# A change to a kernel

A Trainium2 kernel in raw Bass. Each change is traced through the code before it is run; then its result is given, and at the end why.

## The inputs

From the reference program:

~~~python
kernel_name = 'mk_xattn_ffn_d1_seqx_r8_3e4707'
~~~

The reference program's inputs, by name, type and shape:

~~~text
x: float32 [32, 64, 512]
ctx_4096: float32 [32, 64, 512]
pos_BxS2: int32 [32, 64]
mask_BxSxS2_ik0: int32 [32, 64, 64]
L0_xattn_Wq: float32 [512, 4096]
L0_xattn_Wk: float32 [512, 1024]
L0_xattn_Wv: float32 [512, 1024]
L0_xattn_Wo: float32 [4096, 512]
L0_ffn_weight: float32 [512, 512]
L0_ffn_bias: float32 [512]
L0_ffn_gate_w: float32 [8, 512]
L0_ffn_in_channel_scale: float32 [8, 512]
L0_ffn_out_channel_scale: float32 [8, 512]
~~~

## The kernel

This version passes the check below. Parts that the changes do not touch are left out, as marked.

~~~python
import concourse.bass as bass
from concourse import mybir
from contextlib import ExitStack
F32 = mybir.dt.float32
F32R = mybir.dt.float32r
I32 = mybir.dt.int32
ALU = mybir.AluOpType
ACT = mybir.ActivationFunctionType
AX = mybir.AxisListType
def attention_ffn(nc, x, ctx_in, pos, mask, wq, wk, wv, wo, ffn_w, ffn_bias, gate_w, in_scale, out_scale,
                  rope, out):
    B, S, E = x.shape
    D = 128
    H, KVH = wq.shape[1] // D, wk.shape[1] // D
    HG = H // KVH
    NE = gate_w.shape[0]
    MAXPOS = rope.shape[0]
    P = 128
    EC = E // P
    QT = 4
    TILES = B * S // P
    PAIRS = TILES // QT
    BT = PAIRS * P
    SLOTS = QT * KVH
    KQ = 1 + HG
    PROJ = KQ + 1
    CH = PROJ + HG
# ... lines 28 to 30 left out
    SCALE = float(D) ** -0.5
# ... lines 32 to 34 left out
    PLACE = [STREAM.index(c) for c in range(CH)]
    assert CH % RING == 0 and PROJ % WRING == 0 and BT == 512 and 2 * S == P and KVH == TJ + PAIRS + 2
# ... lines 37 to 44 left out
    with stack:
        def sb(name, shape, dt=F32):
            return stack.enter_context(nc.sbuf_tensor(name, shape, dt))
        def sem(name):
            return stack.enter_context(nc.semaphore(name))
        xT_hi, xT_lo = (sb(n, [P, EC, 2 * BT], F32R) for n in ("xT_hi", "xT_lo"))
        cT_hi, cT_lo = (sb(n, [P, EC, 2 * BT], F32R) for n in ("cT_hi", "cT_lo"))
        acc = sb("acc", [P, 2 * PAIRS, E])
        cosT, sinT = sb("cosT", [P, 2 * BT]), sb("sinT", [P, 2 * BT])
        w_hi, w_lo = (sb(n, [P, WRING, EC, P], F32R) for n in ("w_hi", "w_lo"))
        wo_hi, wo_lo = (sb(n, [P, HG, E], F32R) for n in ("wo_hi", "wo_lo"))
        raw = sb("raw", [P, RING, E])
# ... lines 57 to 70 stand in the diff
        srec = sb("srec", [P, 2, 4])
        c_tile, x_tile, f_tile, fT = (sb(n, [P, E]) for n in ("c_tile", "x_tile", "f_tile", "fT"))
        rows = sb("rows", [P, 2 * P])
        pos_i = sb("pos_i", [P, TILES], I32)
        pos_f, pos_w = sb("pos_f", [P, TILES]), sb("pos_w", [P, TILES])
        pos_one, pos_first = sb("pos_one", [P, 1], I32), sb("pos_first", [P, PAIRS], I32)
        s_stat, s_mv = sb("s_stat", [P, PAIRS, 6]), sb("s_mv", [P, PAIRS, 2])
        s_var, s_rstd = sb("s_var", [P, PAIRS]), sb("s_rstd", [P, PAIRS])
        half = sb("half", [P, PAIRS])
        x_stat, f_stat = sb("x_stat", [P, 6]), sb("f_stat", [P, 6])
        x_mv, f_mv = sb("x_mv", [P, 2]), sb("f_mv", [P, 2])
        x_var, f_var = sb("x_var", [P, 1]), sb("f_var", [P, 1])
        x_rstd, f_rstd = sb("x_rstd", [P, 1]), sb("f_rstd", [P, 1])
        gateT = sb("gateT", [P, EC, NE])
        sgnT = sb("sgnT", [P, EC, E], F32R)
        in_sc, out_sc = sb("in_sc", [P, E], F32R), sb("out_sc", [P, E], F32R)
        route, routeT = sb("route", [P, P]), sb("routeT", [P, P], F32R)
        rexp = sb("rexp", [P, NE])
        rmax, rsum, rrec = sb("rmax", [P, 1]), sb("rsum", [P, 1]), sb("rrec", [P, 1])
        bias_b = sb("bias_b", [P, E])
        y = sb("y", [P, E])
# ... lines 92 to 98 stand in the diff
        C_BANK, X_BANK = [aux, sc_ps, tr_ps, o_ps[0]], [chunk[0], chunk[2], o_ps[1], aux]
        ROWS_BANK, SGN_BANK, GATE_BANK = [sc_ps, tr_ps], [sc_ps, tr_ps, o_ps[0], aux], o_ps[1]
        x_first = [x_tile, f_tile, fT, y]
        class FfnBuffers:
            def __init__(self, stat, mv, var, rstd, bank, tile, tile_T, route, routeT, rexp, rmax, rsum, rrec, xs_hi, xs_lo, y):
                self.stat, self.mv, self.var, self.rstd = stat, mv, var, rstd
                self.bank, self.tile, self.tile_T = bank, tile, tile_T
                self.route, self.routeT, self.rexp = route, routeT, rexp
                self.rmax, self.rsum, self.rrec = rmax, rsum, rrec
                self.xs_hi, self.xs_lo, self.y = xs_hi, xs_lo, y
        in_slot = FfnBuffers(f_stat[:, :], f_mv[:, :], f_var[:, :], f_rstd[:, :], aux[:, :], f_tile[:, :], fT[:, :], route[:, :], routeT[:, :], rexp[:, :],
# ... lines 110 to 117 stand in the diff
        PROJ_BANK = [1, 2, 0, 1, 2, 1]
        raw_in = [sem(f"raw_in{r}") for r in range(RING)]
        x_in, c_in, rows_in, mask_in, res_in = (sem(n) for n in ("x_in", "c_in", "rows_in", "mask_in", "res_in"))
        pos_in, gate_in, fw_in, sc_in, bias_in = (sem(n) for n in ("pos_in", "gate_in", "fw_in", "sc_in", "bias_in"))
        out_done = sem("out_done")
        c_first_in, x_first_in = ([sem(f"{n}{p}") for p in range(PAIRS)] for n in ("c_first_in", "x_first_in"))
        pos_first_ok, rows_first_in, route_ok = sem("pos_first_ok"), sem("rows_first_in"), sem("route_ok")
        waits_passed, ident_ok, zeros_ok, consts = (sem(n) for n in ("waits_passed", "ident_ok", "zeros_ok", "consts"))
        pos1, pos2, gate_tr, gate_ok = (sem(n) for n in ("pos1", "pos2", "gate_tr", "gate_ok"))
        fw_neg, fw_sgn, fw_tr, fw_ok, sc_hi, sc_lo = (sem(n) for n in ("fw_neg", "fw_sgn", "fw_tr", "fw_ok", "sc_hi", "sc_lo"))
# ... lines 128 to 137 stand in the diff
        x_tr, x_hi, x_lo, c_tr, c_hi, c_lo = (sem(n) for n in ("x_tr", "x_hi", "x_lo", "c_tr", "c_hi", "c_lo"))
        f_st1, f_st2, f_st3, f_st4, fn_ok = (sem(n) for n in ("f_st1", "f_st2", "f_st3", "f_st4", "fn_ok"))
        fn_tr, fn_T, lg_done, rm_ok, re_ok, rr_ok = (sem(n) for n in ("fn_tr", "fn_T", "lg_done", "rm_ok", "re_ok", "rr_ok"))
        rt_ok, rt_tr, rt_hi, rt_lo = (sem(n) for n in ("rt_ok", "rt_tr", "rt_hi", "rt_lo"))
        isc_done, xs_ok, xs_h, xs_l, osc_done, osc_ok = (sem(n) for n in ("isc_done", "xs_ok", "xs_h", "xs_l", "osc_done", "osc_ok"))
        f_done, biased, y_mul, y_ok = (sem(n) for n in ("f_done", "biased", "y_mul", "y_ok"))
        LAST_STEPS = 8
        block = stack.enter_context(nc.Block())
        class Slot:
            def __init__(self, q, g, ffn, intake):
                self.q, self.g = q, g
# ... lines 149 to 152 left out
                self.attn = n is None or 1 <= n <= SLOTS
                self.wo = n is None or n >= 2
                self.first_attn, self.first_proj = n == 1, n == 0
# ... lines 156 to 158 left out
                side = q % 2
                self.side = side
                self.wo_side = side if not isinstance(g, int) or g >= 2 else 1 - side
                self.new_mask = isinstance(g, int) and g == 0 and (n is None or 0 < n < SLOTS)
        def last_tile(p):
            return TILES - PAIRS + p, PAIRS + p, at_end[p]
        def run_slots(eng, slot, last_step):
            quarter(eng, slot, 0, False, True)
            with eng.Fori(1, QT - 1) as q:
                quarter(eng, slot, q, True, True)
            quarter(eng, slot, QT - 1, True, False)
# ... lines 170 to 176 stand in the diff
            slot(Slot(q, 0, False, False))
            slot(Slot(q, 1, False, False))
            with eng.Fori(TJ, TJ + PAIRS) as g:
                slot(Slot(q, g, has_ffn, has_intake))
            with eng.Fori(TJ + PAIRS, KVH) as g:
                slot(Slot(q, g, False, False))
        def jobs_of(s):
            i = s.g - TJ
            t = ((s.q + 1) * PAIRS + i, (1 - s.side) * PAIRS + i)
            f = ((s.q - 1) * PAIRS + i, (1 - s.side) * PAIRS + i)
            return t, f
        def one(tile):
            return slice(tile, tile + 1) if isinstance(tile, int) else bass.ds(tile, 1)
        def span(start, n):
            return slice(start, start + n) if isinstance(start, int) else bass.ds(start, n)
        def row(buffer, tile):
            return buffer[:, one(tile), :].rearrange("p a n -> p (a n)")
        def row_of(dram, t):
            return dram[bass.ds(t, 1)].rearrange("a p n -> (a p) n")
        def by_chunk(bank):
# ... lines 197 to 202 stand in the diff
        @block.sync
        def _(sp):
            def load_tile(t):
                sp.wait_ge(c_tr, t)
                sp.dma_start(c_tile[:, :], row_of(ctx_t, t)).then_inc(c_in, 16)
                sp.wait_ge(x_tr, t)
                sp.dma_start(x_tile[:, :], row_of(x_t, t)).then_inc(x_in, 16)
            def load_weights(s):
                for n in range(CH):
                    if s.first_proj and n == RING:
                        load_constants()
# ... lines 214 to 218 left out
                    if not (s.first_proj and n < RING):
                        sp.wait_ge(wsplit_lo, s.U * CH + n - RING + 1)
                    if c < PROJ:
                        src = (wk_c[:, :, bass.ts(grp, D)] if c == 0 else
                               wv_c[:, :, bass.ts(grp, D)] if c == PROJ - 1 else
                               wq_c[:, :, bass.ts(grp * HG + (c - 1), D)])
                        sp.dma_start(raw[:, r, :].rearrange("p (c n) -> p c n", n=P), src).then_inc(raw_in[r], 16)
                    else:
                        sp.dma_start(raw[:, r, :], wo[bass.ts(grp * HG + (c - PROJ), D), :]).then_inc(raw_in[r], 16)
            def load_mask(q):
                for h in range(2):
                    sp.dma_start(msk[h * S:(h + 1) * S, :, :].rearrange("s n (b t) -> s n b t", b=2),
                                 mask_t[bass.ds(q * PAIRS, PAIRS)].rearrange("n s b t -> s n b t")).then_inc(mask_in, 16)
            def load_constants():
                load_mask(0)
                sp.dma_start(fw, ffn_w.rearrange("(c p) n -> p c n", p=P)).then_inc(fw_in, 16)
                sp.wait_ge(zeros_ok, 4)
                sp.dma_start(gate_raw[0:NE, :], gate_w).then_inc(gate_in, 16)
                for k in range(3):
                    sp.dma_start(in_raw[32 * k:32 * k + NE, :], in_scale).then_inc(sc_in, 16)
                    sp.dma_start(out_raw[32 * k:32 * k + NE, :], out_scale).then_inc(sc_in, 16)
                sp.dma_start(bias_b[:, :], ffn_bias.rearrange("(a n) -> a n", a=1).to_broadcast([P, E])).then_inc(bias_in, 16)
            def slot(s):
# ... lines 242 to 250 left out
                if s.number == SLOTS:
                    for h in range(HG):
                        n = s.U * CH + h
                        sp.wait_ge(wsplit_lo, n - RING + 1)
                        sp.dma_start(raw[:, n % RING, :], wo[bass.ts((KVH - 1) * HG + h, D), :]).then_inc(raw_in[n % RING], 16)
# ... lines 256 to 258 left out
                sp.dma_start(c_first[:, p, :], row_of(ctx_t, p)).then_inc(c_first_in[p], 16)
            run_slots(sp, slot, lambda s, step, p: None)
        @block.gpsimd
        def _(pool):
            def gather_rows(dst, positions):
                return nc.gpsimd.indirect_dma_start(dst, None, rope, bass.IndirectOffsetOnAxis(ap=positions, axis=0))
            nc.gpsimd.memset(ident[:, :], 0.0).then_inc(ident_ok, 1)
            pool.wait_ge(ident_ok, 1)
            nc.gpsimd.affine_select(out=ident[:, :], in_=ident[:, :], compare_op=ALU.not_equal, fill=1.0,
                                    base=0, pattern=[[-1, P]], channel_multiplier=1).then_inc(ident_ok, 1)
            nc.gpsimd.memset(half[:, :], -0.5).then_inc(consts, 1)
# ... lines 270 to 276 stand in the diff
            nc.gpsimd.tensor_tensor(s_rstd[:, :], s_var[:, :], half[:, :], ALU.pow).then_inc(x_st4, PAIRS)
            def split_lo(s, n):
                c = STREAM[n] if s.proj else PROJ + n
                pool.wait_ge(wsplit_hi, s.U * CH + n + 1)
                if c < PROJ:
                    hi, lo = flat(w_hi[:, c % WRING, :, :]), flat(w_lo[:, c % WRING, :, :])
                else:
                    hi, lo = wo_hi[:, c - PROJ, :], wo_lo[:, c - PROJ, :]
                nc.gpsimd.tensor_tensor(lo, raw[:, n % RING, :], hi.bitcast(F32), ALU.subtract).then_inc(wsplit_lo, 1)
            def gather(t):
# ... lines 287 to 303 left out
            def slot(s):
                t, f = jobs_of(s) if s.ffn or s.intake else (None, None)
                if s.intake:
                    gather(t[0])
                    x_root(t[0])
                if s.ffn:
                    f_root(f[0], in_slot)
                if s.proj:
                    for n in range(3):
                        split_lo(s, n)
# ... lines 314 to 320 stand in the diff
                    nc.gpsimd.memset(scores[:, :, :], MASKED).then_inc(fill_ok, 1)
# ... lines 322 to 329 stand in the diff
                    pool.wait_ge(bias_in, 16)
                if s.new_mask:
                    wait_alone(pool, shifted, s.U * PAIRS)
                    nc.gpsimd.memset(scores[:, :, :], MASKED).then_inc(fill_ok, 1)
                if s.number == SLOTS:
                    for n in range(HG):
                        split_lo(s, n)
            def last_step(s, step, p):
                f, place, b = last_tile(p)
                if step == 0 and p == 0:
                    wait_alone(pool, roped, SLOTS * KQ)
                    nc.gpsimd.memset(swp[:, 0, :], 0.0).then_inc(route_ok, 1)
# ... lines 342 to 351 left out
        def _(act):
            def copy(dst, src):
                return nc.scalar.activation(dst, src, ACT.Copy)
            def split_hi(s, n):
                c = STREAM[n] if s.proj else PROJ + n
                r = n % RING
                act.wait_ge(raw_in[r], 16 * ((CH // RING) * s.U + n // RING + 1))
                if c < PROJ:
                    if not (s.first_proj and c < WRING):
                        act.wait_ge(proj_done, s.U * PROJ + c - WRING + 1)
                    hi = flat(w_hi[:, c % WRING, :, :])
                else:
                    if s.wo:
                        act.wait_ge(outproj_done, (s.U - 1) * PAIRS)
                    hi = wo_hi[:, c - PROJ, :]
                copy(hi, raw[:, r, :]).then_inc(wsplit_hi, 1)
            def v_in_rows(s):
# ... lines 369 to 385 stand in the diff
                    act.wait_ge(outproj_done, (s.U - 2) * PAIRS + p + 1)
                copy(oT_hi[:, p, :, :].rearrange("p h (b s) -> p b h s", b=2),
                     o_ps[p % 2][:, :].rearrange("p (b h s) -> p b h s", b=2, h=HG)).then_inc(o_hi, 1)
            def swap(s, j):
                bank = chunk[PROJ_BANK[j]]
                act.wait_ge(proj_done, s.U * PROJ + j + 1)
                if j >= 2:
                    act.wait_ge(roped, s.U * KQ + j - 1)
                elif not s.first_proj:
                    act.wait_ge(roped, s.U * KQ - j)
                b = swp[:, j % 2, :]
                copy(b[0:D // 2, :], bank[D // 2:D, :])
                copy(b[D // 2:D, :], bank[0:D // 2, :]).then_inc(swapped, 1)
            def v_out(s):
                act.wait_ge(proj_done, (s.U + 1) * PROJ)
                if s.first_proj:
                    act.wait_ge(sc_lo, 2)
                else:
                    act.wait_ge(v_tr, s.U)
                copy(vT[:, :], chunk[PROJ_BANK[PROJ - 1]][:, :]).then_inc(vT_ok, 1)
            def c_split(t, place):
                act.wait_ge(c_tr, t + 1)
                copy(cT_hi[:, :, span(place * P, P)], by_chunk(aux)).then_inc(c_hi, 1)
            def rope_tables(t, place):
                act.wait_ge(rows_tr, t + 1)
                copy(cosT[:, span(place * P, P)], aux[:, 0:P])
                copy(sinT[:, span(place * P, P)], aux[:, P:2 * P]).then_inc(rope_ok, 1)
            def x_split(t, place):
                act.wait_ge(x_tr, t + 1)
                copy(xT_hi[:, :, span(place * P, P)], by_chunk(aux)).then_inc(x_hi, 1)
            def f_transposed(f, b):
                act.wait_ge(fn_tr, f + 1)
                copy(b.tile_T, b.bank).then_inc(fn_T, 1)
            def router_exp(f, b):
                act.wait_ge(rm_ok, f + 1)
                nc.scalar.activation(b.rexp, b.bank[:, 0:NE], ACT.Exp, bias=b.rmax, accum_out=b.rsum).then_inc(re_ok, 1)
            def route_hi(f, b):
                act.wait_ge(rt_tr, f + 1)
                copy(b.routeT, b.bank[:, 0:P]).then_inc(rt_hi, 1)
            def xs_split(f, b):
                act.wait_ge(xs_ok, f + 1)
                copy(b.xs_hi, b.tile_T).then_inc(xs_h, 1)
            def out_scales(f, b):
# ... lines 429 to 431 left out
                copy(b.y, b.bank).then_inc(osc_ok, 1)
# ... lines 433 to 437 left out
            def slot(s):
                t, f = jobs_of(s) if s.ffn or s.intake else (None, None)
                if s.attn:
                    v_in_rows(s)
                if s.proj and not s.first_proj:
                    split_hi(s, 0)
                    split_hi(s, 1)
                if s.attn:
                    exp_pair(s, 0)
                if s.intake:
                    c_split(*t)
                if s.proj:
                    split_hi(s, 2)
                if s.attn:
                    exp_pair(s, 1)
# ... lines 453 to 464 stand in the diff
                    for n in range(HG):
                        split_hi(s, n)
                if s.ffn:
                    f_transposed(f[0], in_slot)
                if s.proj:
# ... lines 470 to 476 stand in the diff
                if s.proj:
                    split_hi(s, 4)
# ... lines 479 to 485 stand in the diff
                if s.proj:
                    split_hi(s, 6)
                    swap(s, 2)
                    split_hi(s, 7)
                if s.first_proj:
                    ffn_constants()
                if s.attn:
                    out_hi(s, 3)
                if s.ffn:
                    xs_split(f[0], in_slot)
# ... lines 496 to 513 left out
            def ffn_constants():
                act.wait_ge(gate_tr, 1)
                copy(gateT[:, :, :], by_chunk(GATE_BANK)[:, :, 0:NE]).then_inc(gate_ok, 1)
                act.wait_ge(sc_in, 16 * 6)
                copy(in_sc[:, :], in_raw[:, :]).then_inc(sc_hi, 1)
                copy(out_sc[:, :], out_raw).then_inc(sc_hi, 1)
                for c in range(EC):
                    act.wait_ge(fw_tr, c + 1)
                    copy(sgnT[:, c, :], SGN_BANK[c][:, :]).then_inc(fw_ok, 1)
            def first_quarter():
                for p in range(PAIRS):
                    act.wait_ge(c_tr, p + 1)
                    copy(cT_hi[:, :, bass.ts(p, P)], by_chunk(C_BANK[p])).then_inc(c_hi, 1)
                split_hi(first_slot, 0)
                for p in range(PAIRS):
                    act.wait_ge(x_tr, p + 1)
                    copy(xT_hi[:, :, bass.ts(p, P)], by_chunk(X_BANK[p])).then_inc(x_hi, 1)
                split_hi(first_slot, 1)
                for i in range(PAIRS // 2):
                    act.wait_ge(rows_tr, 2 * i + 2)
                    copy(cosT[:, bass.ts(i, 2 * P)], ROWS_BANK[i][:, 0:2 * P])
                    copy(sinT[:, bass.ts(i, 2 * P)], ROWS_BANK[i][:, 2 * P:4 * P]).then_inc(rope_ok, 2)
# ... lines 536 to 543 left out
        def _(dve):
            def lo_of(dst, src, hi):
                return nc.vector.tensor_tensor(dst, src, hi.bitcast(F32), ALU.subtract)
            def add_out(s, p):
                dve.wait_ge(outproj_done, (s.U - 2) * PAIRS + p + 1)
                a = row(acc, s.wo_side * PAIRS + p)
                nc.vector.tensor_tensor(a, chunk[OUT_BANK[p]][:, :], a, ALU.add).then_inc(added, 1)
            def soft_a(s, p):
# ... lines 552 to 562 left out
                sc = scores[:, p, :].rearrange("p (a t) -> p a t", t=S)
                nc.vector.tensor_reduce(mx, sc, AX.X, ALU.max).then_inc(maxed, 1)
                dve.wait_ge(maxed, n + 1)
                if not (s.first_attn and p < 2):
                    dve.wait_ge(probs_tr, n - 1)
                nc.vector.tensor_tensor(probs[:, p % 2, :, :, :].rearrange("p a b t -> p (a b) t"), sc,
                                        mx.unsqueeze(2).to_broadcast([P, 4, S]), ALU.subtract).then_inc(shifted, 1)
            def soft_b(s, p):
                n = (s.U - 1) * PAIRS + p
                e = probs[:, p % 2, :, :, :].rearrange("p a b t -> p (a b) t")
                dve.wait_ge(exped, n + 1)
                nc.vector.tensor_reduce(ssum[:, p % 2, :], e, AX.X, ALU.add).then_inc(summed, 1)
                dve.wait_ge(summed, n + 1)
                nc.vector.reciprocal(srec[:, p % 2, :], ssum[:, p % 2, :]).then_inc(recd, 1)
# ... lines 577 to 588 stand in the diff
                      o_ps[p % 2][:, :].rearrange("p (b h s) -> p b h s", b=2, h=HG),
                      oT_hi[:, p, :, :].rearrange("p h (b s) -> p b h s", b=2)).then_inc(o_lo, 1)
            def rotate(s, j):
# ... lines 592 to 610 stand in the diff
                dve.wait_ge(rows_tr, t)
                nc.vector.tensor_scalar(pos_one[:, :], pos_f[:, one(t)], 0.0, float(MAXPOS - 1), ALU.max, ALU.min).then_inc(pos_ok, 1)
            def tile_stats(src, stat, mv, var, st1, st2, st3, n):
                nc.vector.bn_stats(stat, src).then_inc(st1, 1)
                wait_alone(dve, st1, n + 1)
                nc.vector.bn_aggr(mv, stat).then_inc(st2, 1)
                dve.wait_ge(st2, n + 1)
                nc.vector.tensor_scalar(var, mv[:, 1:2], EPS, None, ALU.add).then_inc(st3, 1)
            def x_stats(t):
                dve.wait_ge(x_in, 16 * (t - PAIRS + 1))
                tile_stats(x_tile[:, :], x_stat[:, :], x_mv[:, :], x_var[:, :], x_st1, x_st2, x_st3, t)
            def x_norm(t):
                dve.wait_ge(x_st4, t + 1)
                nc.vector.tensor_scalar(x_tile[:, :], x_tile[:, :], x_mv[:, 0:1], x_rstd[:, :],
                                        ALU.subtract, ALU.mult).then_inc(xn_ok, 1)
            def c_lo_split(t, place):
                dve.wait_ge(c_hi, t + 1)
                lo_of(cT_lo[:, :, span(place * P, P)], by_chunk(aux), cT_hi[:, :, span(place * P, P)]).then_inc(c_lo, 1)
            def x_lo_split(t, place):
                dve.wait_ge(x_hi, t + 1)
                lo_of(xT_lo[:, :, span(place * P, P)], by_chunk(aux), xT_hi[:, :, span(place * P, P)]).then_inc(x_lo, 1)
            def f_stats(f, place, b):
                tile_stats(row(acc, place), b.stat, b.mv, b.var, f_st1, f_st2, f_st3, f)
            def f_norm(f, place, b):
                dve.wait_ge(f_st4, f + 1)
                nc.vector.tensor_scalar(b.tile, row(acc, place), b.mv[:, 0:1], b.rstd,
                                        ALU.subtract, ALU.mult).then_inc(fn_ok, 1)
            def router_max(f, b):
                dve.wait_ge(lg_done, f + 1)
                nc.vector.tensor_reduce(b.rmax, b.bank[:, 0:NE], AX.X, ALU.max, negate=True).then_inc(rm_ok, 1)
            def routing(f, b):
# ... lines 642 to 644 left out
                nc.vector.tensor_scalar(b.route[:, 0:96].rearrange("p (a n) -> p a n", n=32)[:, :, 0:NE],
                                        b.rexp.unsqueeze(1).to_broadcast([P, 3, NE]), b.rrec, None,
                                        ALU.mult).then_inc(rt_ok, 1)
            def route_lo(f, b):
                dve.wait_ge(rt_hi, f + 1)
                lo_of(b.routeT[64:96, :], b.bank[64:96, 0:P], b.routeT[64:96, :]).then_inc(rt_lo, 1)
            def scale_in(f, b):
                dve.wait_ge(isc_done, f + 1)
                nc.vector.tensor_tensor(b.tile_T, b.bank, b.tile_T, ALU.mult).then_inc(xs_ok, 1)
            def finish(f, b):
                dve.wait_ge(f_done, f + 1)
                dve.wait_ge(osc_ok, f + 1)
                nc.vector.tensor_tensor(b.y, b.bank, b.y, ALU.mult).then_inc(y_mul, 1)
            def slot(s):
                t, f = jobs_of(s) if s.ffn or s.intake else (None, None)
                if s.intake:
                    pick_positions(t[0])
                    x_stats(t[0])
                if s.ffn:
                    dve.wait_ge(added, s.q * KVH * PAIRS)
# ... lines 665 to 670 stand in the diff
                    soft_a(s, 0)
                if s.ffn:
                    f_norm(*f, in_slot)
                if s.intake:
                    c_lo_split(*t)
                if s.wo:
                    add_out(s, 1)
                if s.attn:
                    soft_b(s, 0)
                    soft_a(s, 1)
                if s.wo:
                    add_out(s, 2)
# ... lines 683 to 689 stand in the diff
                    add_out(s, 3)
# ... lines 691 to 700 stand in the diff
                    rotate(s, 0)
                if s.attn:
                    out_lo(s, 1)
                if s.ffn:
# ... lines 705 to 711 stand in the diff
                    out_lo(s, 2)
                if s.ffn:
                    route_lo(f[0], in_slot)
                if s.proj:
                    rotate(s, 2)
                if s.first_proj:
                    scales_lo()
                if s.ffn:
                    scale_in(f[0], in_slot)
                if s.attn:
                    out_lo(s, 3)
# ... lines 723 to 748 left out
            def first_positions():
# ... lines 750 to 752 left out
                nc.vector.tensor_scalar(pos_w[:, :], pos_f[:, :], 0.0, float(MAXPOS), ALU.is_lt, ALU.mult).then_inc(pos2, 1)
# ... lines 754 to 759 left out
            def first_quarter():
                for p in range(PAIRS):
# ... lines 762 to 764 left out
                    here = bass.ts(p, P)
                    lo_of(cT_lo[:, :, here], by_chunk(C_BANK[p]), cT_hi[:, :, here]).then_inc(c_lo, 1)
                for p in range(PAIRS):
                    dve.wait_ge(x_st1, p + 1)
                    nc.vector.bn_aggr(s_mv[:, p, :], s_stat[:, p, :]).then_inc(x_st2, 1)
                dve.wait_ge(x_st2, PAIRS)
                nc.vector.tensor_scalar(s_var[:, :].unsqueeze(2), s_mv[:, :, 1:2], EPS, None, ALU.add).then_inc(x_st3, PAIRS)
                dve.wait_ge(x_st4, PAIRS)
                for p in range(PAIRS):
                    nc.vector.tensor_scalar(x_first[p][:, :], acc[:, p, :], s_mv[:, p, 0:1], s_rstd[:, p:p + 1],
                                            ALU.subtract, ALU.mult).then_inc(xn_ok, 1)
                for p in range(PAIRS):
                    dve.wait_ge(x_hi, p + 1)
                    here = bass.ts(p, P)
                    lo_of(xT_lo[:, :, here], by_chunk(X_BANK[p]), xT_hi[:, :, here]).then_inc(x_lo, 1)
# ... lines 780 to 790 stand in the diff
                lo_of(in_sc[32:64, :], in_raw[32:64, :], in_sc[32:64, :]).then_inc(sc_lo, 1)
                lo_of(out_sc[32:64, :], out_raw[32:64, :], out_sc[32:64, :]).then_inc(sc_lo, 1)
            first_positions()
            first_quarter()
            run_slots(dve, slot, last_step)
        @block.tensor
        def _(pe):
            def transpose(dst, src):
                return nc.tensor.transpose(dst, src, ident[:, :])
            def transpose_tile(bank, src):
                for c in range(EC):
                    last = transpose(bank[:, bass.ts(c, P)], src[:, bass.ts(c, P)])
                return last
            def split_products(bank, operands):
                last, n = None, len(operands)
                for i, (a_hi, a_lo, b_hi, b_lo) in enumerate(operands):
                    nc.tensor.matmul(bank, a_hi, b_hi, start=i == 0, stop=False)
                    nc.tensor.matmul(bank, a_hi, b_lo, start=False, stop=False)
                    last = nc.tensor.matmul(bank, a_lo, b_hi, start=False, stop=i == n - 1)
                return last
            def out_proj(s, p):
# ... lines 812 to 816 left out
                elif p == 0:
                    pe.wait_ge(cos_done, (s.U - 1) * KQ + 3)
                elif p == 1:
                    pe.wait_ge(vT_ok, s.U)
                else:
                    pe.wait_ge(cos_done, (s.U - 1) * KQ + 5)
                if p == 0:
                    pe.wait_ge(wsplit_lo, SLOTS * CH + HG if s.after_last else s.U * CH)
                pe.wait_ge(o_lo, n + 1)
                split_products(chunk[OUT_BANK[p]][:, :],
                               [(oT_hi[:, p, h, :], oT_lo[:, p, h, :], wo_hi[:, h, :], wo_lo[:, h, :])
                                for h in range(HG)]).then_inc(outproj_done, 1)
# ... lines 829 to 836 stand in the diff
            def scores_of(s, p):
                n = (s.U - 1) * PAIRS + p
                pe.wait_ge(roped, s.U * KQ)
                if not (s.first_attn and p == 0):
                    pe.wait_ge(masked, n)
                for hp in range(HG // 2):
                    for b in range(2):
                        at = 2 * p + b
                        last = nc.tensor.matmul(sc_ps[:, bass.ts(2 * hp + b, S)], qT[:, hp, bass.ts(at, P)],
                                                kT[:, bass.ts(at, S)], start=True, stop=True)
                last.then_inc(scores_done, 1)
            def probs_T(s, p):
                n = (s.U - 1) * PAIRS + p
                pe.wait_ge(probs_ok, n + 1)
# ... lines 851 to 869 stand in the diff
                if j < 3 and s.wo:
                    pe.wait_ge(added, (s.U - 2) * PAIRS + 2 + j)
                elif j == 0 and not s.first_proj:
                    pe.wait_ge(vT_ok, s.U)
                elif j == 1 and not s.first_proj:
                    pe.wait_ge(cos_done, s.U * KQ)
                elif j == 2 and not s.first_proj:
                    pe.wait_ge(cos_done, (s.U - 1) * KQ + 3)
                elif j >= 3:
                    pe.wait_ge(cos_done, s.U * KQ + [1, 2, 4][j - 3])
                pe.wait_ge(wsplit_lo, s.U * CH + PLACE[j] + 1)
                src_hi, src_lo = (xT_hi, xT_lo) if 0 < j < PROJ - 1 else (cT_hi, cT_lo)
                here = span(s.side * BT, BT)
                split_products(chunk[PROJ_BANK[j]][:, :],
                               [(w_hi[:, j % WRING, c, :], w_lo[:, j % WRING, c, :], src_hi[:, c, here], src_lo[:, c, here])
                                for c in range(EC)]).then_inc(proj_done, 1)
            def t_context(t):
                pe.wait_ge(c_in, 16 * (t - PAIRS + 1))
                transpose_tile(aux, c_tile).then_inc(c_tr, 1)
# ... lines 889 to 902 left out
            def t_logits(f, b):
                pe.wait_ge(fn_T, f + 1)
                for c in range(EC):
                    last = nc.tensor.matmul(b.bank[:, 0:NE], b.tile_T[:, bass.ts(c, P)], gateT[:, c, :],
                                            start=c == 0, stop=c == EC - 1)
                last.then_inc(lg_done, 1)
            def t_route(f, b):
                pe.wait_ge(rt_ok, f + 1)
                transpose(b.bank[:, 0:P], b.route).then_inc(rt_tr, 1)
            def t_in_scales(f, b):
                pe.wait_ge(rt_lo, f + 1)
                for c in range(EC):
                    last = nc.tensor.matmul(b.bank[:, bass.ts(c, P)], in_sc[:, bass.ts(c, P)], b.routeT,
# ... lines 916 to 920 left out
            def t_product(f, b):
                pe.wait_ge(osc_ok, f + 1)
                pe.wait_ge(xs_l, f + 1)
                for c in range(EC):
                    nc.tensor.matmul(b.bank, b.xs_hi[:, bass.ts(c, P)], sgnT[:, c, :], start=c == 0, stop=False)
                    last = nc.tensor.matmul(b.bank, b.xs_lo[:, bass.ts(c, P)], sgnT[:, c, :],
                                            start=False, stop=c == EC - 1)
                last.then_inc(f_done, 1)
            def slot(s):
                if s.number == 1:
                    pe.wait_ge(gate_ok, 1)
                    pe.wait_ge(fw_ok, EC)
# ... lines 933 to 936 left out
                if s.attn:
# ... lines 938 to 943 left out
                if s.attn:
# ... lines 945 to 949 left out
                if s.attn:
# ... lines 951 to 956 left out
                if s.attn:
# ... lines 958 to 964 left out
                if s.attn:
# ... lines 966 to 971 left out
                if s.attn:
# ... lines 973 to 978 left out
                if s.first_proj:
                    ffn_constants()
                if s.attn:
# ... lines 982 to 1000 left out
            def first_quarter():
# ... lines 1002 to 1011 left out
                for p in range(PAIRS):
# ... lines 1013 to 1015 left out
                    transpose(bank[:, bass.ts(i, P)], rows_first[:, p, 0:P])
                    transpose(bank[:, bass.ts(2 + i, P)], rows_first[:, p, P:2 * P]).then_inc(rows_tr, 1)
            def ffn_constants():
# ... lines 1019 to 1021 left out
                transpose_tile(GATE_BANK, gate_raw).then_inc(gate_tr, 1)
                pe.wait_ge(fw_sgn, EC)
                for c in range(EC):
                    for o in range(EC):
                        last = transpose(SGN_BANK[c][:, bass.ts(o, P)], fw[:, o, bass.ts(c, P)])
# ... lines 1027 to 1050 left out
~~~

## The check

Each version is built for the chip and then run in the instruction-level simulator with its race detector on. The run must end, and the outputs must be finite and agree with the reference within bounds. A version can fail by a data race, a semaphore race, a deadlock, NaN or inf, wrong values, a read of memory that it has not written, or a refusal by the build. The simulator fills memory that was never written with NaN and refuses most reads of bytes that still belong to an earlier tile.

## Change 1, to the kernel above

~~~diff
--- before.py
+++ after.py
@@ -57,14 +57,14 @@
         qT = sb("qT", [P, HG // 2, 2 * BT])
         kT = sb("kT", [P, BT])
         vT = sb("vT", [P, BT])
-        v = sb("v", [P, PAIRS, D])
+        v_hi, v_lo = (sb(n, [P, PAIRS, D], F32R) for n in ("v_hi", "v_lo"))
         oT_hi, oT_lo = (sb(n, [P, PAIRS, HG, P], F32R) for n in ("oT_hi", "oT_lo"))
         scores = sb("scores", [P, PAIRS, 2 * P])
         msk = sb("msk", [P, PAIRS, P], I32)
         probs = sb("probs", [P, 2, 2, 2, S])
-        pT = sb("pT", [P, 2, 2, 2 * P])
+        pT_hi, pT_lo = (sb(n, [P, 2, 2 * P], F32R) for n in ("pT_hi", "pT_lo"))
         swp = sb("swp", [P, 2, BT])
-        rot = sb("rot", [P, 2, BT])
+        rot = sb("rot", [P, BT])
         ident = sb("ident", [P, P])
         smax = sb("smax", [P, 2, 4])
         ssum = sb("ssum", [P, 2, 4])
@@ -92,7 +92,7 @@
         xs_hi, xs_lo = sb("xs_hi", [P, E], F32R), sb("xs_lo", [P, E], F32R)
         four_tiles = qT[:, :, :].rearrange("p a (b n) -> p (a b) n", n=E)
         fw, c_first, rows_first = acc[:, PAIRS:2 * PAIRS, :], four_tiles, scores
-        in_raw, out_raw, gate_raw = vT, v[:, :, :].rearrange("p a n -> p (a n)"), c_tile
+        in_raw, out_raw, gate_raw = vT, swp[:, 1, :], c_tile
         chunk = [stack.enter_context(nc.psum_tensor(f"chunk{i}", [P, 512], F32)) for i in range(3)]
         sc_ps, tr_ps, aux = (stack.enter_context(nc.psum_tensor(n, [P, 512], F32)) for n in ("sc_ps", "tr_ps", "aux"))
         o_ps = [stack.enter_context(nc.psum_tensor(f"o_ps{i}", [P, 512], F32)) for i in range(2)]
@@ -110,8 +110,9 @@
                              rmax[:, :], rsum[:, :], rrec[:, :], xs_hi[:, :], xs_lo[:, :], y[:, :])
         at_end = [FfnBuffers(s_stat[:, p, :], s_mv[:, p, :], s_var[:, p:p + 1], s_rstd[:, p:p + 1],
                              [aux, sc_ps, tr_ps, o_ps[0]][p][:, :], raw[:, p, :], four_tiles[:, p, :],
-                             swp[:, 0, bass.ts(p, P)], cT_hi[:, p, 0:P], rot[:, 0, 32 * p:32 * p + NE],
-                             rot[:, 1, 4 * p:4 * p + 1], rot[:, 1, 4 * p + 1:4 * p + 2], rot[:, 1, 4 * p + 2:4 * p + 3],
+                             swp[:, 0, bass.ts(p, P)], cT_hi[:, p, 0:P], rot[:, 32 * p:32 * p + NE],
+                             rot[:, P + 4 * p:P + 4 * p + 1], rot[:, P + 4 * p + 1:P + 4 * p + 2],
+                             rot[:, P + 4 * p + 2:P + 4 * p + 3],
                              xT_hi[:, p, 0:E], xT_lo[:, p, 0:E],
                              (cosT if p < 2 else sinT)[:, bass.ts(p % 2, E)]) for p in range(PAIRS)]
         OUT_BANK = [0, 1, 2, 0]
@@ -128,10 +129,10 @@
         wsplit_hi, wsplit_lo = sem("wsplit_hi"), sem("wsplit_lo")
         proj_done, outproj_done = sem("proj_done"), sem("outproj_done")
         swapped, cos_done, sin_done, roped = sem("swapped"), sem("cos_done"), sem("sin_done"), sem("roped")
-        vT_ok, v_tr, v_ok = sem("vT_ok"), sem("v_tr"), sem("v_ok")
+        vT_ok, v_tr, v_h, v_ok = sem("vT_ok"), sem("v_tr"), sem("v_h"), sem("v_ok")
         scores_done, masked, maxed, shifted = sem("scores_done"), sem("masked"), sem("maxed"), sem("shifted")
         exped, summed, recd, probs_ok = sem("exped"), sem("summed"), sem("recd"), sem("probs_ok")
-        probs_tr, pT_a, pT_b = sem("probs_tr"), sem("pT_a"), sem("pT_b")
+        probs_tr, pT_h, pT_l = sem("probs_tr"), sem("pT_h"), sem("pT_l")
         pv_done, o_hi, o_lo, added, fill_ok = (sem(n) for n in ("pv_done", "o_hi", "o_lo", "added", "fill_ok"))
         pos_ok, rows_tr, rope_ok = sem("pos_ok"), sem("rows_tr"), sem("rope_ok")
         x_st1, x_st2, x_st3, x_st4, xn_ok = (sem(n) for n in ("x_st1", "x_st2", "x_st3", "x_st4", "xn_ok"))
@@ -170,7 +171,7 @@
             slot(Slot(QT, 0, False, False))
             last_slot = Slot(QT, 1, False, False)
             for turn in range(PAIRS + LAST_STEPS - 1):
-                for p in range(PAIRS):
+                for p in reversed(range(PAIRS)):
                     if 0 <= turn - p < LAST_STEPS:
                         last_step(last_slot, turn - p, p)
         def quarter(eng, slot, q, has_ffn, has_intake):
@@ -197,6 +198,8 @@
             return bank[:, :].rearrange("p (c n) -> p c n", n=P)
         def flat(ap):
             return ap.rearrange("p c n -> p (c n)")
+        def flat2(buffer):
+            return buffer[:, :, :].rearrange("p b n -> p (b n)")
         def wait_alone(eng, semaphore, count):
             eng.wait_ge(semaphore, count)
             eng.sem_inc(waits_passed, 1)
@@ -270,7 +273,7 @@
             wait_alone(pool, pos_first_ok, 1)
             for p in range(PAIRS):
                 gather_rows(rows_first[:, p, :], pos_first[:, p:p + 1]).then_inc(rows_first_in, 16)
-            for zeros in (gate_raw[:, :], in_raw[:, :], out_raw, route[:, :], pT[:, :, :, :]):
+            for zeros in (gate_raw[:, :], in_raw[:, :], out_raw, route[:, :], pT_hi[:, :, :].bitcast(F32), pT_lo[:, :, :].bitcast(F32)):
                 nc.gpsimd.memset(zeros, 0.0).then_inc(zeros_ok, 1)
             pool.wait_ge(consts, 1)
             pool.wait_ge(x_st3, PAIRS)
@@ -314,7 +317,7 @@
                 if s.ffn:
                     add_bias(*f)
                 if s.proj:
-                    for n in range(3, 8):
+                    for n in range(3, 7):
                         split_lo(s, n)
                 if s.first_proj:
                     wait_alone(pool, rows_tr, PAIRS)
@@ -322,8 +325,8 @@
                 if s.ffn:
                     xs_lo_split(f[0], in_slot)
                 if s.proj:
-                    split_lo(s, 8)
-                    split_lo(s, 9)
+                    for n in range(7, CH):
+                        split_lo(s, n)
                 if s.ffn:
                     add_residual(*f, in_slot)
                 if s.number == 1:
@@ -369,17 +372,18 @@
                 act.wait_ge(v_tr, s.U)
                 if not s.first_attn:
                     act.wait_ge(pv_done, (s.U - 1) * PAIRS)
-                copy(v[:, :, :].rearrange("p a n -> p (a n)"), tr_ps[:, :]).then_inc(v_ok, 1)
+                copy(flat2(v_hi), tr_ps[:, :]).then_inc(v_h, 1)
             def exp_pair(s, p):
                 act.wait_ge(shifted, (s.U - 1) * PAIRS + p + 1)
                 e = probs[:, p % 2, :, :, :].rearrange("p a b t -> p (a b t)")
                 nc.scalar.activation(e, e, ACT.Exp, scale=SCALE).then_inc(exped, 1)
-            def pT_first(s, p):
+            def pT_hi_split(s, p):
                 n = (s.U - 1) * PAIRS + p
                 act.wait_ge(probs_tr, n + 1)
-                if not (s.first_attn and p < 2):
-                    act.wait_ge(pv_done, n - 1)
-                copy(pT[0:S, p % 2, 0, :], tr_ps[0:S, 0:2 * P]).then_inc(pT_a, 1)
+                if not (s.first_attn and p == 0):
+                    act.wait_ge(pv_done, n)
+                copy(pT_hi[0:S, 0, :], tr_ps[0:S, 0:2 * P])
+                copy(pT_hi[S:P, 1, :], tr_ps[S:P, 0:2 * P]).then_inc(pT_h, 1)
             def out_hi(s, p):
                 act.wait_ge(pv_done, (s.U - 1) * PAIRS + p + 1)
                 if not s.first_attn:
@@ -453,12 +457,12 @@
                 if s.intake:
                     rope_tables(*t)
                 if s.attn:
-                    pT_first(s, 0)
+                    pT_hi_split(s, 0)
                     exp_pair(s, 2)
                 if s.intake:
                     x_split(*t)
                 if s.attn:
-                    pT_first(s, 1)
+                    pT_hi_split(s, 1)
                     exp_pair(s, 3)
                     out_hi(s, 0)
                 if s.number == SLOTS:
@@ -470,7 +474,7 @@
                     swap(s, 0)
                     split_hi(s, 3)
                 if s.attn:
-                    pT_first(s, 2)
+                    pT_hi_split(s, 2)
                     out_hi(s, 1)
                 if s.ffn:
                     router_exp(f[0], in_slot)
@@ -479,7 +483,7 @@
                     swap(s, 1)
                     split_hi(s, 5)
                 if s.attn:
-                    pT_first(s, 3)
+                    pT_hi_split(s, 3)
                     out_hi(s, 2)
                 if s.ffn:
                     route_hi(f[0], in_slot)
@@ -577,12 +581,14 @@
                 dve.wait_ge(recd, n + 1)
                 nc.vector.tensor_tensor(e, e, srec[:, p % 2, :].unsqueeze(2).to_broadcast([P, 4, S]),
                                         ALU.mult).then_inc(probs_ok, 1)
-            def pT_second(s, p):
-                n = (s.U - 1) * PAIRS + p
-                dve.wait_ge(probs_tr, n + 1)
-                if not (s.first_attn and p < 2):
-                    dve.wait_ge(pv_done, n - 1)
-                nc.vector.tensor_copy(pT[S:P, p % 2, 1, :], tr_ps[S:P, 0:2 * P]).then_inc(pT_b, 1)
+            def v_lo_split(s):
+                dve.wait_ge(v_h, s.U)
+                lo_of(flat2(v_lo), tr_ps[:, :],
+                      flat2(v_hi)).then_inc(v_ok, 1)
+            def pT_lo_split(s, p):
+                dve.wait_ge(pT_h, (s.U - 1) * PAIRS + p + 1)
+                lo_of(pT_lo[0:S, 0, :], tr_ps[0:S, 0:2 * P], pT_hi[0:S, 0, :])
+                lo_of(pT_lo[S:P, 1, :], tr_ps[S:P, 0:2 * P], pT_hi[S:P, 1, :]).then_inc(pT_l, 1)
             def out_lo(s, p):
                 dve.wait_ge(o_hi, (s.U - 1) * PAIRS + p + 1)
                 lo_of(oT_lo[:, p, :, :].rearrange("p h (b s) -> p b h s", b=2),
@@ -592,19 +598,23 @@
                 n = s.U * KQ + j
                 k = j % 2
                 here = span(s.side * BT, BT)
+                if s.first_proj and j == 0:
+                    dve.wait_ge(fw_sgn, EC)
+                else:
+                    dve.wait_ge(roped, n)
                 dve.wait_ge(swapped, n + 1)
-                nc.vector.tensor_tensor(rot[:, k, :], chunk[PROJ_BANK[j]][:, :], cosT[:, here], ALU.mult).then_inc(cos_done, 1)
+                nc.vector.tensor_tensor(rot[:, :], chunk[PROJ_BANK[j]][:, :], cosT[:, here], ALU.mult).then_inc(cos_done, 1)
                 nc.vector.tensor_tensor(swp[:, k, :], swp[:, k, :], sinT[:, here], ALU.mult).then_inc(sin_done, 1)
                 if s.attn and j == 0:
                     dve.wait_ge(scores_done, s.U * PAIRS)
                 dve.wait_ge(cos_done, n + 1)
                 dve.wait_ge(sin_done, n + 1)
                 if j == 0:
-                    dst, a, b = kT[:, :], rot[:, k, :], swp[:, k, :]
+                    dst, a, b = kT[:, :], rot[:, :], swp[:, k, :]
                 else:
                     h = j - 1
                     dst = qT[:, h // 2, :].rearrange("p (b a s) -> p b a s", a=2, s=S)[:, :, h % 2, :]
-                    a = rot[:, k, :].rearrange("p (b s) -> p b s", s=S)
+                    a = rot[:, :].rearrange("p (b s) -> p b s", s=S)
                     b = swp[:, k, :].rearrange("p (b s) -> p b s", s=S)
                 nc.vector.tensor_tensor(dst, a, b, ALU.add).then_inc(roped, 1)
             def pick_positions(t):
@@ -665,6 +675,8 @@
                     f_stats(*f, in_slot)
                 if s.wo:
                     add_out(s, 0)
+                if s.attn:
+                    v_lo_split(s)
                 if s.intake:
                     x_norm(t[0])
                 if s.attn:
@@ -683,7 +695,7 @@
                 if s.attn:
                     soft_b(s, 1)
                     soft_a(s, 2)
-                    pT_second(s, 0)
+                    pT_lo_split(s, 0)
                 if s.intake:
                     x_lo_split(*t)
                 if s.wo:
@@ -691,10 +703,10 @@
                 if s.attn:
                     soft_b(s, 2)
                     soft_a(s, 3)
-                    pT_second(s, 1)
+                    pT_lo_split(s, 1)
                     soft_b(s, 3)
                     out_lo(s, 0)
-                    pT_second(s, 2)
+                    pT_lo_split(s, 2)
                 if s.first_proj:
                     ffn_constants()
                 if s.proj:
@@ -705,7 +717,7 @@
                     router_max(f[0], in_slot)
                     routing(f[0], in_slot)
                 if s.attn:
-                    pT_second(s, 3)
+                    pT_lo_split(s, 3)
                 if s.proj:
                     rotate(s, 1)
                 if s.attn:
@@ -780,11 +792,11 @@
             def ffn_constants():
                 dve.wait_ge(fw_in, 16)
                 for c in range(EC):
-                    if c >= 2:
-                        dve.wait_ge(fw_sgn, c - 1)
-                    nc.vector.tensor_scalar(rot[:, c % 2, :], fw[:, c, :], 0.0, None, ALU.is_lt).then_inc(fw_neg, 1)
+                    if c > 0:
+                        dve.wait_ge(fw_sgn, c)
+                    nc.vector.tensor_scalar(rot[:, :], fw[:, c, :], 0.0, None, ALU.is_lt).then_inc(fw_neg, 1)
                     dve.wait_ge(fw_neg, c + 1)
-                    nc.vector.scalar_tensor_tensor(fw[:, c, :], fw[:, c, :], 0.0, rot[:, c % 2, :],
+                    nc.vector.scalar_tensor_tensor(fw[:, c, :], fw[:, c, :], 0.0, rot[:, :],
                                                    ALU.is_gt, ALU.subtract).then_inc(fw_sgn, 1)
             def scales_lo():
                 dve.wait_ge(sc_hi, 2)
@@ -829,8 +841,7 @@
             def v_rows(s):
                 pe.wait_ge(vT_ok, s.U)
                 if not s.first_attn:
-                    pe.wait_ge(pT_a, (s.U - 1) * PAIRS)
-                    pe.wait_ge(pT_b, (s.U - 1) * PAIRS)
+                    pe.wait_ge(pT_l, (s.U - 1) * PAIRS)
                 for p in range(PAIRS):
                     last = transpose(tr_ps[:, bass.ts(p, D)], vT[:, bass.ts(p, P)])
                 last.then_inc(v_tr, 1)
@@ -851,19 +862,16 @@
                 if p == 0:
                     pe.wait_ge(v_ok, s.U)
                 else:
-                    pe.wait_ge(pT_a, n)
-                    pe.wait_ge(pT_b, n)
+                    pe.wait_ge(pT_l, n)
                 for hp in range(2):
                     last = transpose(tr_ps[:, bass.ts(hp, P)], probs[:, p % 2, hp, :, :].rearrange("p b t -> p (b t)"))
                 last.then_inc(probs_tr, 1)
             def values(s, p):
                 n = (s.U - 1) * PAIRS + p
-                pe.wait_ge(pT_a, n + 1)
-                pe.wait_ge(pT_b, n + 1)
+                pe.wait_ge(pT_l, n + 1)
                 if not (s.first_attn and p < 2):
                     pe.wait_ge(o_lo, n - 1)
-                nc.tensor.matmul(o_ps[p % 2][:, :], v[:, p, :], pT[:, p % 2, :, :].rearrange("p b n -> p (b n)"),
-                                 start=True, stop=True).then_inc(pv_done, 1)
+                split_products(o_ps[p % 2][:, :], [(v_hi[:, p, :], v_lo[:, p, :], flat2(pT_hi), flat2(pT_lo))]).then_inc(pv_done, 1)
             def project(s, j):
                 if s.first_proj and j < 2:
                     pe.wait_ge(c_lo if j == 0 else x_lo, PAIRS)
~~~

### Trace

1. The diff, in order:
- `v` becomes `v_hi, v_lo` (F32R). `pT` becomes `pT_hi, pT_lo`, with no `p % 2` slot. `rot` shrinks from `[P, 2, BT]` to `[P, BT]`.
- `out_raw` moves from `v` to `swp[:, 1, :]`.
- `at_end` takes rexp, rmax, rsum and rrec from the flat `rot`.
- Semaphores: `v_h` is added, and `pT_a, pT_b` become `pT_h, pT_l`.
- The last steps run in `reversed(range(PAIRS))`. `flat2` is added.
- The Pool zeroing list now has six entries: gate_raw, in_raw, out_raw, route, pT_hi, pT_lo.
- Pool `split_lo` calls regroup as 3..6 and then 7..CH-1.
- ACT: `v_in_rows` writes v_hi, and `pT_first` becomes `pT_hi_split`.
- DVE: `v_lo_split` and `pT_lo_split` are added. `rotate` gains waits on `fw_sgn` or `roped`. `ffn_constants` uses the single `rot`.
- PE: waits move to `pT_l`, and `values` uses `split_products`.

2. Sizes. PAIRS = BT / P = 4. KVH = TJ + PAIRS + 2, and TJ starts the range after slots 0 and 1. `swap` and `PROJ_BANK` (six entries) give PROJ = 6, so HG = 4, KQ = 5 and CH = 10. Per partition, v goes 2048 to 4096 bytes, pT stays at 4096 (old 2·2·256·4, new 2·2·256·4), and rot goes 4096 to 2048. The net growth is zero, so no space question arises.

3. pT single buffering. Could ACT and DVE overwrite pT while PE reads it? `pT_hi_split(s, p)` waits `pv_done >= n` unless it is the first. With n = 1 it needs pv_done 1, so `values(0)` has finished. `pT_lo_split` waits `pT_h >= n + 1`, which follows that. `values` waits `pT_l >= n + 1`, and the DVE increment sits on the second subtraction of a FIFO engine. In tr_ps, both readers finish before `pT_l`, and `probs_T` waits `pT_l >= n`. ACT and DVE do not meet in that bank because DVE waits for ACT's increment. The reuse is ordered.

4. Does the new chain deadlock? ACT runs exp 0, exp 1, pT_hi 0, exp 2, pT_hi 1, exp 3, out_hi 0, pT_hi 2. DVE runs soft_b 1, soft_a 2, pT_lo 0, soft_b 2, soft_a 3, pT_lo 1, soft_b 3, out_lo 0, pT_lo 2. pT_hi 1 needs values 0, which needs pT_lo 0, which needs pT_h 1. soft_a 2 needs probs_tr 1. soft_b 3 needs exp 3, which follows pT_hi 1, whose pv_done 1 is already possible after pT_lo 0. On the ACT and DVE sides there is no cycle. PE's slot order is left out, so its interleaving cannot be read.

5. v split. `v_in_rows` waits `v_tr` and, after the first, `pv_done >= (U-1)*4`; `v_lo_split` waits `v_h >= U` and increments `v_ok`, and `probs_T(0)` waits `v_ok`. Both halves are written before `values` reads them, and tr_ps is not rewritten before `v_ok`.

6. Zero blocks of pT. `pT_hi[0:S, 1]` and `pT_hi[S:P, 0]` are never written by the splits. Who writes them? The memsets through `.bitcast(F32)` do, for both buffers. Pool then runs later `split_lo` calls, whose `wsplit_lo` counts PE must see long before `values`. GpSimd writes SBUF here, which is legal.

7. rot single buffering. `rotate(j)` waits `roped >= n`, so the previous add has read `rot` before the multiply writes it. At first_proj with j = 0 it waits `fw_sgn >= EC`, so the last scalar_tensor_tensor has read it. In `ffn_constants`, `fw_sgn >= c` covers c = 1..3. At the end, rexp ranges start at 0, 32, 64 and 96, and the statistics start at 128: disjoint.

8. out_raw on `swp[:, 1, :]`. Who else touches this half during the first projection slot? The writers and readers of out_raw are:
- Pool: `nc.gpsimd.memset(zeros, 0.0)` on out_raw.
- Sync: `sp.dma_start(out_raw[32 * k:32 * k + NE, :], out_scale).then_inc(sc_in, 16)`, after `zeros_ok >= 4`, inside `load_constants` at `n == RING` of the first slot. The count 4 still covers gate, in, out and route.
- ACT: `act.wait_ge(sc_in, 16 * 6)`, then `copy(out_sc[:, :], out_raw)`, in `ffn_constants`.
- DVE: `lo_of(out_sc[32:64, :], out_raw[32:64, :], ...)` in `scales_lo`, after `rotate(s, 2)`.

ACT's slot with proj set also runs, in order, `swap(s, 0)`, split 3, split 4, `swap(s, 1)`, split 5, split 6, `swap(s, 2)`, split 7, and only then `ffn_constants()`. In `swap`, `b = swp[:, j % 2, :]`, so j = 1 writes all 128 partitions of `swp[:, 1, :]`. Its guard is `if s.proj`, with no exclusion for first_proj.

9. Is `swap(s, 1)` ordered with the out_scale DMAs? Its waits at first_proj are `proj_done >= 2` and nothing else: j < 2 skips the first `roped` wait, and `elif not s.first_proj` skips the other. `proj_done` 2 comes from `project(s, 1)`, which waits `x_lo >= 4` and `wsplit_lo >= PLACE[1] + 1`. Those lead to raw loads, x tiles and splits. The printed wait on `sc_in` is in ACT's `ffn_constants`, later in the same queue. Those raw loads are issued before the scale DMAs, so they prove nothing of them: the Trainium skill's DMA page says that two DMAs on one queue are not ordered in completion, and only the full semaphore count is. So DMA writes to partitions 0.., 32.. and 64.. of `swp[:, 1, :]` and ACT writes to the same bytes are unordered.

10. Consequence on either schedule. If the DMA lands first, `swap(s, 1)` replaces the scales by projection halves, `rotate(s, 1)` multiplies them in place by sinT, and out_sc copies that, zero rows included. If it lands late, it corrupts the query-head swap data. The old home, `v`, was not written by the rope path. `in_raw = vT` remains guarded by `act.wait_ge(sc_lo, 2)` in `v_out`; no matching wait protects `swp[:, 1, :]`.

11. Remaining places. The reversed order of last steps interleaves four tiles with separate buffers; the omitted bodies of last_step cannot be checked. The Pool regrouping still issues splits 3..9 once each, in order.

12. Weighing. The pT, v and rot changes close by their waits. The alias of out_raw with `swp[:, 1, :]` is certain to collide in the first projection slot, as unordered DMA and ACT writes. Wrong values would follow too, but the race detector should meet the unordered pair first. The forecast is a data race.

Verdict before the run: it fails with a data race (chance of passing: 4 in 100).

### Result

The version failed with a data race.

~~~text
RaceCondition: Single-core race (core 0)
WRITE(swp) without proper synchronization with prior op WRITE(swp) that updates sc_in to 32, but this WRITE only waited on sc_in >= 0. The prior op is SDMA packets on HWDGE queue of SP (qSPDynamicHW) engines 0,1,2,3,4,5,6,7 (#15 on engine 0).
Prior Instruction I-68 :  SP DMACopy out=[dt.float32@swp_set+512:[[1024, 8], [1, 512]]] in=[dt.float32@in_L0_ffn_out_channel_scale_set:[[512, 8], [1, 512]]] queue=qSPDynamicHW mode=Copy oob_is_err=True cce_op=AluOpType.bypass single_packet=False ant_dge_precooked=True  update:S[sc_in]+=16
Current Instruction I-1635 : ACT Activation wait:S[proj_done]>=2 out=[dt.float32@swp_set+512:[[1024, 64], [1, 512]]] in=[dt.float32@chunk2_set+32768:[[512, 64], [1, 512]], 0, 1, 0] func=ActivationFunctionType.Copy 
~~~

## Trying a fix

Steps 8 and 9 found it: I-68 is the `out_scale` load into `swp[:, 1, :]` (offset 512), bringing `sc_in` to 32; I-1635 is `swap(s, 1)`, waiting only `proj_done` 2. `out_raw` needs a buffer idle until `scales_lo`; `probs` has exactly 512 F32 elements per partition.

~~~diff
--- before.py
+++ after.py
@@ -93,5 +93,5 @@
         four_tiles = qT[:, :, :].rearrange("p a (b n) -> p (a b) n", n=E)
         fw, c_first, rows_first = acc[:, PAIRS:2 * PAIRS, :], four_tiles, scores
-        in_raw, out_raw, gate_raw = vT, swp[:, 1, :], c_tile
+        in_raw, out_raw, gate_raw = vT, probs[:, :, :, :, :].rearrange("p a b c t -> p (a b c t)"), c_tile
         chunk = [stack.enter_context(nc.psum_tensor(f"chunk{i}", [P, 512], F32)) for i in range(3)]
         sc_ps, tr_ps, aux = (stack.enter_context(nc.psum_tensor(n, [P, 512], F32)) for n in ("sc_ps", "tr_ps", "aux"))
~~~

`probs` is first written by `soft_a` in slot 1. Before it, DVE's `v_lo_split` waits `v_h`, which follows `v_tr`, `vT_ok` and `sc_lo` 2, so both scale reads are finished. No space is added, and F32 needs no bitcast. The remaining risk is a left-out use of `probs`, or a hidden fault in the new `pT` and `v` splits, the narrower `rot` or the reversed last steps; passing is still likelier than not. Chance of passing: 82 in 100.

The patched version passed the check.

The run confirms that moving `out_raw` to `probs` closes the race, and this check found no fault in the `pT`, `v`, `rot` or last-step changes behind it; the patched version was not run on a chip. The patch cures the fault: the swap half no longer holds the scales, no wait is added and the rest of the change stands. The guess that a left-out line might use `probs` did not come true in this check.

## Why change 1 failed

The rule that decides the case is on the DMA page of the Trainium skill: DMA data has landed only at the full semaphore count. Before the change, `v` was first written after the start-up by `v_in_rows`, behind `v_tr`, `vT_ok` and the `act.wait_ge(sc_lo, 2)` of `v_out`. A chip would be harmed too (not run): even if the load lands first, `swap(s, 1)` overwrites the scales before `out_sc` is copied.

The trace in hindsight. Steps 8 and 9 decided it: the order of ACT's queue and the single wait `proj_done >= 2`. One step is false. Step 10 says `rotate(s, 1)` multiplies the half by sinT "and out_sc copies that"; `swap(s, 2)` waits only `roped >= 1` from DVE, which is `rotate(s, 0)`, and no printed wait orders DVE's multiply before ACT's copy, so `out_sc` may take either state. By the printed lines that is a further unordered pair on the same alias, which no message shows, and it is gone in the patched version. Step 4 left PE's interleaving open and step 11 the bodies of `last_step`; the patched version, which keeps both, settles them for the simulator.

To carry over. When a start-up staging buffer is aliased onto another working buffer, list every writer of that buffer, the first slot's included. For a writer that must come after the staging, find the wait, direct or through a chain, that orders it after the last staging read; for one that must come before, find what orders the load after it and after the last read of what it wrote. A wait on the load's full semaphore count alone would order the writer after the load, but would still let it overwrite the staged values before they are read.
